# A change to a kernel

A Trainium2 kernel in raw Bass. Each change is traced through the code before it is run; then its result is given, and at the end why.

## The inputs

From the reference program:

~~~python
kernel_name = 'mk_decoder_preln_d1_seqx_r8_6a9439'
~~~

The reference program's inputs, by name, type and shape:

~~~text
x: float32 [4, 256, 128]
ctx_1024: float32 [4, 64, 128]
L0_attn_w_qkv: float32 [128, 384]
L0_attn_ln_w: float32 [128]
L0_attn_w_proj: float32 [128, 128]
L0_xattn_ln_gamma: float32 [128]
L0_xattn_ln_beta: float32 [128]
L0_xattn_w_q: float32 [128, 1024]
L0_xattn_w_kv: float32 [128, 2048]
L0_xattn_w_out: float32 [1024, 128]
L0_xattn_b_out: float32 [128]
L0_xattn_gate: float32 [1]
L0_ffn_router_w: float32 [16, 128]
L0_ffn_bias: float32 [16]
L0_ffn_gate_w: float32 [16, 128, 128]
L0_ffn_up_w: float32 [16, 128, 128]
L0_ffn_down_w: float32 [16, 128, 128]
L0_ffn_sh_gate_w: float32 [128, 256]
L0_ffn_sh_up_w: float32 [128, 256]
L0_ffn_sh_down_w: float32 [256, 128]
~~~

## The kernel

This version passes the check below. Parts that the changes do not touch are left out, as marked.

~~~python
from contextlib import ExitStack
import concourse.bass as bass
from concourse import mybir
F32 = mybir.dt.float32
F32R = mybir.dt.float32r
ALU = mybir.AluOpType
ACT = mybir.ActivationFunctionType
AX = mybir.AxisListType
P = 128
QUAD = 32
def decoder_layer(
    nc: bass.Bass,
    x_in: bass.AP,
    ctx_in: bass.AP,
    w_qkv: bass.AP,
    ln_w: bass.AP,
    w_proj: bass.AP,
    gamma: bass.AP,
    beta: bass.AP,
    w_q: bass.AP,
    w_kv: bass.AP,
    w_out: bass.AP,
# ... lines 23 to 33 left out
):
    B, T, D = x_in.shape
    NT = B * T // P
    TPB = T // P
    LS = 32
    HD = 8
    H1 = D // HD
    NR = 4
    NG = P // LS
    HR = H1 // NR
    VA = HR * (HD + 1)
    CTX = ctx_in.shape[1]
    INNER = w_q.shape[1]
    DH = 64
    H2 = INNER // DH
    NPAIR = H2 // 2
    E, _, F = gate_w.shape
    NSH = sh_gate_w.shape[1] // F
    NE = E + NSH
    NGRP = 4
    EPG = E // NGRP
    TOPK = 4
    CHUNK = 512
    NCH = B * T // CHUNK
    TPC = CHUNK // P
    RING = 4
    SPREAD = 8
    LN_EPS = 1e-5
    RMS_EPS = 1e-6
    NEG = -3.0e38
    assert D == P and F == P and CTX == 64 and HR == 4 and NR * QUAD == P and LS == QUAD
    with ExitStack() as ctx:
        def sb(name, shape, dt=F32):
            return ctx.enter_context(nc.sbuf_tensor(name, shape, dt))
        def sem(name):
            return ctx.enter_context(nc.semaphore(name))
        wide = ctx.enter_context(nc.psum_tensor("banks", [P, 8, 512], F32))
# ... lines 71 to 164 left out
        comb_rows = nc.dram_tensor("comb_rows", [E, B * T], F32, kind="Internal").ap()
# ... lines 166 to 227 left out
        res1_s = sem("residual1")
        f_ready = sem("fold_ready")
        f_copied = sem("fold_copied")
        S2_s = sem("scores2")
        mx2_s = sem("max2")
        sub2_s = sem("sub2")
        p2_s = sem("exp2")
        sum2_s = sem("sum2")
        rs2_s = sem("rs2")
        pn2_s = sem("p2_normed")
        p2T_s = sem("p2_transposed")
        p2Tc_s = sem("p2T_copied")
        o2_s = sem("out2")
        res2_s = sem("residual2")
        wsplit_hi = sem("w_hi")
        wsplit_lo = sem("w_lo")
        x3T_s = sem("x3T_copied")
        x3hi_s = sem("x3hi")
        x3lo_s = sem("x3lo")
        lg_s = sem("logits")
        eneg_s = sem("exp_logits")
        route = sem("route_step")
        comb_s = sem("combine_ready")
        h_s = sem("h_done")
        u_s = sem("u_done")
        sil_s = sem("silu_done")
        g_s = sem("act_done")
        dsplit_hi = sem("down_hi")
        dsplit_lo = sem("down_lo")
        combTp_s = sem("combine_transposed")
        combT_s = sem("combT_copied")
        dn_full_l = sem("dn_full_loaded")
        rows_s = sem("combine_rows_written")
        spread_l = [sem(f"combine_spread{i}") for i in range(SPREAD)]
        scale_s = sem("act_scaled")
        scale_early = sem("act_scaled_by_vector")
        ahi_s = sem("act_hi")
        alo_s = sem("act_lo")
        plo_s = sem("act_lo_by_pool")
        ysum_s = sem("sum_copied")
        ysumT_s = sem("sum_transposed")
        y_s = sem("down_done")
        acc_s = sem("accumulated")
        XA = [bank[n] for n in (0, 1, 6, 7)]
        XB = [bank[n] for n in (2, 3, 4, 5)]
        PV, P1T = bank[4], bank[5]
        FOLD = 6
        OUT2 = bank[4]
        PT2 = [bank[5], bank[6]]
        T1 = bank[7]
        XN2COL, X3COL, LGCOL, RWCOL = 0, 2 * P, 3 * P, 3 * P
        YTCOL, PROJCOL = NR * VA, NR * VA + P
        DOWN_SPLITS = {0: range(0, 5), 1: range(5, 9)}
        UNITS = [("sh", 0, 0), ("sh", 1, 0), ("ex", 0, 0), ("sh", 0, 1), ("sh", 1, 1)]
        UNITS += [("ex", e, 0) for e in range(1, RING)] + [("ex", e, 1) for e in range(RING)]
        UNITS += [("ex", e, c) for e in range(RING, E) for c in range(NCH)]
        NK = len(UNITS)
        NS = NK - NCH
        ROUTED = [k for k in range(NS) if UNITS[k][0] == "ex"]
        DOWNS = [0, 1, 3, 4, 2] + list(range(5, NS))
        place = {k: n for n, k in enumerate(DOWNS)}
        WHOLE = [0, 1, 3, 4, 2, 5, 6, 7, 8, 9, 10, 11]
        PARTED = [k for k in DOWNS if k not in WHOLE]
        BY_POOL = []
        BY_DVE = [k for k in PARTED if k not in BY_POOL]
        def chunk(k):
            return UNITS[k][2]
        def weight_no(k):
            kind, e, c = UNITS[k]
            return e if kind == "sh" else NSH + e
        def uses_over(n):
            return max(k for k in range(NK) if weight_no(k) == n) + 1
        def act_of(k):
            return act[:, k % 8, :] if k % 8 < 4 else act_more[:, k % 8 - 4, :]
        def units_of_chunk(c):
            return [k for k in DOWNS if chunk(k) == c]
        def wait_scaled(engine, j):
            if j < RING:
                engine.wait_ge(scale_early, j + 1)
            else:
                engine.wait_ge(scale_s, j - RING + 1)
        def wait_rest(engine, k):
            if k in WHOLE:
                if k in ROUTED:
                    wait_scaled(engine, ROUTED.index(k))
                else:
                    engine.wait_ge(g_s, k + 1)
            elif k in BY_POOL:
                engine.wait_ge(plo_s, BY_POOL.index(k) + 1)
            else:
                engine.wait_ge(alo_s, BY_DVE.index(k) + 1)
        SUM = [bank[5], bank[6]]
        SUMT = [bank[7], bank[4]]
        LAST_BANKS = ((0, 0, 1, 1), (2, 3, 5, 6))
        units_before = [("ctx", 0), ("wq", 0), ("kv", 0), ("kv", 1)]
        units_at = {
            0: ([("kv", 2)], [("kv", 3)]),
            1: ([("A", 0)], [("kv", 4)]),
            2: ([("kv", 5)], [("A", 1)]),
            3: ([("kv", 6)], [("A", 2)]),
            4: ([("kv", 7)], [("A", 3)]),
            5: ([("VW", 0)], []),
            6: ([("x2", 0)], [("VW", 1)]),
            7: ([("x2", 1)], [("VW", 2)]),
            8: ([("x2", 2)], [("VW", 3)]),
            9: ([("rw", 0)], []),
            10: ([("x2", 3)], []),
        }
        units = units_before + [u for i in sorted(units_at) for us in units_at[i] for u in us]
        unit_no = {u: n for n, u in enumerate(units)}
        STEPS = 2 * NT + 3
        def fold_banks(u):
            if u[0] == "ctx":
                return {7}
            if u[0] == "wq":
                return {4, 5}
            if u[0] == "kv":
                return {{0: 2, 1: 3, 3: 4}.get(u[1], FOLD)}
            if u[0] in ("x2", "rw"):
                return {FOLD + 1}
            return {FOLD, FOLD + 1}
        def copies_before(u, banks=None):
            n = unit_no[u]
            return max([m + 1 for m in range(n) if fold_banks(units[m]) & (banks or fold_banks(u))], default=0)
        def units_of(i, part):
            return units_at[i][part] if i in units_at else []
        block = ctx.enter_context(nc.Block())
        @block.sync
        def _(sp):
            xt = x_in.rearrange("b (n p) d -> b p n d", p=P)
            def load_expert(e, slot):
                ed = bass.ds(e, 1)
                sp.dma_start(gu_w[:, slot, 0, :], gate_w[ed].rearrange("e d f -> (e d) f")).then_inc(gu_l[slot], 16)
                sp.dma_start(gu_w[:, slot, 1, :], up_w[ed].rearrange("e d f -> (e d) f")).then_inc(gu_l[slot], 16)
# ... lines 362 to 384 left out
            def load_next(n):
                sp.wait_ge(wsplit_lo, n - RING + 1)
                load_expert(n - NSH, n % RING)
            def spread_combine(j):
                k = ROUTED[j]
                e, c = UNITS[k][1], chunk(k)
                sp.wait_ge(rows_s, 16 * (c + 1))
                if j >= SPREAD:
                    wait_scaled(sp, j - SPREAD)
                sp.dma_start(spread[:, j % SPREAD, :],
                             comb_rows[e, c * CHUNK:(c + 1) * CHUNK].partition_broadcast(P)).then_inc(spread_l[j % SPREAD], 16)
            def write_rows(c):
                sp.wait_ge(combT_s, c + 1)
                sp.dma_start(comb_rows[:, c * CHUNK:(c + 1) * CHUNK], combT[:, c * CHUNK:(c + 1) * CHUNK]).then_inc(rows_s, 16)
# ... lines 399 to 421 left out
            sp.wait_ge(stored, 16 * NT)
        def norm_p2(engine, t):
            engine.wait_ge(rs2_s, t + 1)
            engine.tensor_tensor(p2[:, t % 4, :, :], p2[:, t % 4, :, :],
                                 rs2[:, t % 2, :].unsqueeze(2).to_broadcast([P, H2, CTX]), ALU.mult).then_inc(pn2_s, 1)
        def scale_act(engine, j):
            k = ROUTED[j]
            engine.wait_ge(g_s, k + 1)
            engine.wait_ge(spread_l[j % SPREAD], 16 * (j // SPREAD + 1))
            engine.tensor_tensor(act_of(k), act_of(k), spread[:, j % SPREAD, :], ALU.mult).then_inc(
                scale_early if j < RING else scale_s, 1)
        @block.gpsimd
        def _(pool):
            def norm_scale(n, t, scale, eps):
                pool.wait_ge(mv_s[n], t + 1)
                pool.tensor_scalar(ve[:, n, t, :], mv[:, n, t, 1:2], scale, eps, ALU.mult, ALU.add).then_inc(ve_s[n], 1)
                pool.tensor_scalar(nmean[:, n, t, :], mv[:, n, t, 0:1], -1.0, 0.0,
                                   ALU.mult, ALU.add).then_inc(nm_s[n], 1)
                pool.wait_ge(ve_s[n], t + 1)
                pool.tensor_tensor(rstd[:, n, t, :], ve[:, n, t, :], half[:, 0:1], ALU.pow).then_inc(rstd_s[n], 1)
            def norm_apply(n, t, dst):
                pool.wait_ge(rstd_s[n], t + 1)
                if n == 2 and t >= 2:
                    pool.wait_ge(xT_s[n], t - 1)
                pool.wait_ge(nm_s[n], t + 1)
                pool.tensor_scalar(dst, x[:, t, :], nmean[:, n, t, :], rstd[:, n, t, :],
                                   ALU.add, ALU.mult).then_inc(xn_s[n], 1)
# ... lines 449 to 462 left out
            def norm_scale_pair(p):
                pool.wait_ge(mv_s[0], 2 * (p + 1))
                pool.tensor_scalar(ve[:, 0, 2 * p:2 * p + 2, :], mv[:, 0, 2 * p:2 * p + 2, 1:2], 1.0, LN_EPS,
                                   ALU.mult, ALU.add).then_inc(ve_s[0], 1)
                pool.wait_ge(ve_s[0], p + 1)
                pool.tensor_tensor(rstd[:, 0, 2 * p:2 * p + 2, :], ve[:, 0, 2 * p:2 * p + 2, :],
                                   half[:, 0:1].unsqueeze(1).to_broadcast([P, 2, 1]), ALU.pow).then_inc(rstd_s[0], 1)
            def rms(p):
                pool.wait_ge(ss_s, p + 1)
                pool.tensor_scalar(ms[:, p, :], ss[:, p, :], 1.0 / D, RMS_EPS, ALU.mult, ALU.add).then_inc(ms_s, 1)
                pool.wait_ge(ms_s, p + 1)
                pool.tensor_tensor(rqk[:, p, :, :].rearrange("p a n -> p (a n)"), ms[:, p, :],
                                   half[:, 0:1].to_broadcast([P, 4]), ALU.pow).then_inc(rqk_s, 1)
            def causal_mask():
                pool.wait_ge(rqk_s, 2)
                for g in range(NG):
                    q = causal4[QUAD * g:QUAD * (g + 1), :, :]
                    pool.affine_select(out=q, in_=q, compare_op=ALU.is_ge, fill=NEG, base=0,
                                       pattern=[[0, HR], [-1, LS]], channel_multiplier=1).then_inc(const_r, 1)
                    pool.wait_ge(const_r, g + 1)
            def value_ones():
                pool.wait_ge(vbd_zero, 2)
                pool.wait_ge(rqk_s, 3)
                for h in range(HR):
                    pool.memset(vbd[QUAD * h:QUAD * (h + 1), :, :, :, h, HD:HD + 1], 1.0).then_inc(vbd_one, 1)
                    pool.wait_ge(vbd_one, h + 1)
            def late_constants():
                pool.memset(keep[:, :, 0:1], 0.0).then_inc(late_r, 1)
            def bias_times_gate():
                pool.wait_ge(row_l, 16)
                pool.wait_ge(tg_r, 1)
                pool.tensor_scalar(biasrow[:, :], row[:, :], tgate[0:CTX, :], 0.0, ALU.mult, ALU.add).then_inc(bias_g, 1)
            def add_bias():
                pool.wait_ge(bias_g, 1)
                pool.wait_ge(f_copied, unit_no[("VW", 0)] + 1)
                pool.tensor_tensor(vo_fold[0:CTX, 0, :, :], vo_fold[0:CTX, 0, :, :],
                                   biasrow[:, :].unsqueeze(1).to_broadcast([CTX, B, D]), ALU.add).then_inc(bias_in, 1)
            def split_down(m):
                if m == 0:
                    pool.wait_ge(dn_l, 32)
                ws = slice(2 * m, min(2 * m + 2, NE - 1))
                pool.tensor_tensor(dn_hi[:, ws, :], dn_w[:, ws, :],
                                   zero_col[:, 0:ws.stop - ws.start].unsqueeze(2).to_broadcast([P, ws.stop - ws.start, D]),
                                   ALU.add).then_inc(dsplit_hi, 1)
                pool.wait_ge(dsplit_hi, m + 1)
                pool.tensor_tensor(dn_lo[:, ws, :], dn_w[:, ws, :], dn_hi[:, ws, :].bitcast(F32),
                                   ALU.subtract).then_inc(dsplit_lo, 1)
            def rest_act(k):
                m = PARTED.index(k)
                pool.wait_ge(ahi_s, m + 1)
                pool.tensor_tensor(act_lo[:, m % 3, :], act_of(k), act_hi[:, m % 3, :].bitcast(F32),
                                   ALU.subtract).then_inc(plo_s, 1)
            def split_weights(n, slot, turn):
                pool.wait_ge(gu_l[slot], turn * 32 + 32)
                pool.tensor_tensor(gu_hi[:, slot, :, :], gu_w[:, slot, :, :],
                                   zero_col[:, :].unsqueeze(2).to_broadcast([P, 2, F]), ALU.add).then_inc(wsplit_hi, 1)
                pool.wait_ge(wsplit_hi, n + 1)
                pool.tensor_tensor(gu_lo[:, slot, :, :], gu_w[:, slot, :, :], gu_hi[:, slot, :, :].bitcast(F32),
                                   ALU.subtract).then_inc(wsplit_lo, 1)
            norm_scale_pair(0)
            norm_scale_pair(1)
            norm_scale_pair(2)
            rms(0)
            norm_scale_pair(3)
            rms(1)
            causal_mask()
            rms(2)
            value_ones()
            rms(3)
            late_constants()
            for i in range(STEPS):
                if 2 <= i < NT + 2:
                    norm_scale(1, i - 2, 1.0 + LN_EPS, LN_EPS * LN_EPS)
                    norm_apply(1, i - 2, xn2[:, i - 2, :])
                if 3 <= i < 3 + RING:
                    split_weights(i - 3, i - 3, 0)
                for m in DOWN_SPLITS.get(i, ()):
                    split_down(m)
                if i == 3 + RING - 1:
                    bias_times_gate()
                if i == NT - 1:
                    add_bias()
                if i == NT:
                    norm_p2(pool, 0)
                if NT + 3 <= i < 2 * NT + 3:
                    norm_scale(2, i - NT - 3, 1.0, LN_EPS)
                    norm_apply(2, i - NT - 3, xn3[:, (i - NT - 3) % 2, :])
                if NT + 2 <= i < 2 * NT:
                    norm_p2(pool, i - NT - 1)
            def rest_weights(n):
                pool.wait_ge(wsplit_hi, n + 1)
                pool.tensor_tensor(gu_lo[:, n % RING, :, :], gu_w[:, n % RING, :, :], gu_hi[:, n % RING, :, :].bitcast(F32),
                                   ALU.subtract).then_inc(wsplit_lo, 1)
            rest_weights(4)
            rest_weights(5)
            rest_weights(6)
            rest_weights(7)
            scale_act(pool, 4)
            scale_act(pool, 5)
            rest_weights(8)
            scale_act(pool, 6)
            rest_weights(9)
            scale_act(pool, 7)
            for j in range(8, len(ROUTED)):
                scale_act(pool, j)
                if j >= 10 and j % 2 == 0 and (j + 10) // 2 < NE:
                    rest_weights((j + 10) // 2)
        @block.scalar
        def _(sc):
            def copy_xnT(p):
                sc.wait_ge(xT_s[0], p + 1)
                sc.copy(xnT[:, p, :], XA[p][:, 0:2 * P]).then_inc(xnT_s, 1)
            def square(p):
                sc.wait_ge(qk_s, p + 1)
                if p >= 2:
                    sc.wait_ge(ss_s, p - 1)
                sc.activation(sq[:, p % 2, :, :, :].rearrange("p a n d -> p (a n d)"), XB[p], ACT.Square).then_inc(sq_s, 1)
            def copy_q(p):
                sc.copy(q_raw[:, p, :, :], XB[p].rearrange("p (a n d) -> p a n d", a=2, n=2)[:, :, 0, :]).then_inc(q_s, 1)
            def copy_qT(p):
                sc.wait_ge(qTp_s, p + 1)
                sc.copy(qT[:, p, :], XA[p][:, 0:2 * P]).then_inc(qT_s, 1)
            def copy_v(p):
                sc.wait_ge(v_s, p + 1)
                if p == 0:
                    sc.wait_ge(vbd_zero, 2)
                for h in range(HR):
                    hs = slice(QUAD * h, QUAD * (h + 1))
                    last = sc.copy(vbd[hs, 2 * p:2 * p + 2, :, :, h, 0:HD].rearrange("p t g r d -> p (t g r) d"),
                                   XA[p][hs, 2 * P:4 * P].rearrange("p (c d) -> p c d", d=HD))
                last.then_inc(vbd_s, 1)
            def gate_tanh():
                sc.wait_ge(rowb_l, 32)
                sc.activation(tgate[:, :], rowb[:, E:E + 1], ACT.Tanh).then_inc(tg_r, 1)
            def exp1(t):
                sc.wait_ge(sub1_s, t + 1)
                if t >= 2:
                    sc.wait_ge(p1T_s, t - 1)
                sc.activation(p1[:, t % 2, :], s1[:, t % 2, :, :].rearrange("p r k -> p (r k)"),
                              ACT.Exp).then_inc(p1_s, 1)
            def copy_p1T(t):
                sc.wait_ge(p1T_s, t + 1)
                if t >= 2:
                    sc.wait_ge(y1_s, t - 1)
                sc.copy(p1T[:, t % 2, :, :].rearrange("p r q -> p (r q)"), P1T).then_inc(p1Tc_s, 1)
            def copy_yT(t):
                sc.wait_ge(yTp_s, t + 1)
                if t >= 2:
                    sc.wait_ge(o1_s, t - 1)
                sc.copy(yT[:, t % 2, :], PV[:, YTCOL:YTCOL + P]).then_inc(yT_s, 1)
# ... lines 613 to 647 left out
            def exp2(t):
                p = p2[:, t % 4, :, :].rearrange("p h k -> p (h k)")
                sc.wait_ge(sub2_s, t + 1)
                sc.activation(p, p, ACT.Exp).then_inc(p2_s, 1)
            def copy_p2T(t):
                for n in range(2):
                    sc.wait_ge(p2T_s, 2 * t + n + 1)
                    if t >= 1:
                        sc.wait_ge(o2_s, t)
                    sc.copy(p2T[:, 4 * n:4 * n + 4, :].rearrange("p j q -> p (j q)"), PT2[n]).then_inc(p2Tc_s, 1)
            def silu(k):
                sc.wait_ge(h_s, k + 1)
                if k >= 2:
                    sc.wait_ge(g_s, k - 1)
                sc.activation(sil[:, k % 2, :], bank[2 * (k % 2)], ACT.Silu).then_inc(sil_s, 1)
            def round_weights(n):
                sc.wait_ge(gu_l[n % RING], n // RING * 32 + 32)
                sc.wait_ge(u_s, uses_over(n - RING))
                sc.copy(gu_hi[:, n % RING, :, :].rearrange("p w f -> p (w f)"),
                        gu_w[:, n % RING, :, :].rearrange("p w f -> p (w f)")).then_inc(wsplit_hi, 1)
            def round_act(k):
                if k in ROUTED:
                    wait_scaled(sc, ROUTED.index(k))
                else:
                    sc.wait_ge(g_s, k + 1)
                m = PARTED.index(k)
                if m >= 3:
                    sc.wait_ge(y_s, place[PARTED[m - 3]] + 1)
                sc.copy(act_hi[:, m % 3, :], act_of(k)).then_inc(ahi_s, 1)
            def copy_combT(c):
                sc.wait_ge(combTp_s, c + 1)
                sc.copy(combT[:, c * CHUNK:(c + 1) * CHUNK], bank[4][0:E, :]).then_inc(combT_s, 1)
            def copy_sum(c):
                sc.wait_ge(y_s, place[units_of_chunk(c)[-1]] + 1)
                sc.copy(ysum[:, c, :], SUM[c]).then_inc(ysum_s, 1)
            def copy_x3T(t):
                sc.wait_ge(xT_s[2], t + 1)
                if t >= 2:
                    sc.wait_ge(x3lo_s, t - 1)
                    sc.wait_ge(lg_s, t - 1)
                sc.copy(x3T[:, t % 2, :], T1[:, X3COL:X3COL + P]).then_inc(x3T_s, 1)
                sc.wait_ge(x3T_s, t + 1)
                sc.copy(x3hi[:, t * P:(t + 1) * P], x3T[:, t % 2, :]).then_inc(x3hi_s, 1)
            early, late = slice(0, TPC), slice(TPC, NT)
            def exp_logits(ts):
                sc.wait_ge(lg_s, ts.stop)
                sc.activation(eneg[:, ts, :].rearrange("p t e -> p (t e)"), T1[:, LGCOL + ts.start * E:LGCOL + ts.stop * E],
                              ACT.Exp, scale=-1.0).then_inc(eneg_s, 1)
# ... lines 696 to 724 left out
            for i in range(NT):
                if i >= 1:
                    copy_p1T(i - 1)
                for u in units_of(i, 0):
                    copy_fold(u)
                exp1(i)
                for u in units_of(i, 1):
                    copy_fold(u, 0)
                if i >= 1:
                    copy_yT(i - 1)
                for u in units_of(i, 1):
                    copy_fold(u, 1)
                if i == 2:
                    gate_tanh()
            copy_p1T(NT - 1)
            for u in units_of(NT, 0):
                copy_fold(u)
            exp2(0)
            for u in units_of(NT, 1):
                copy_fold(u, 0)
            copy_yT(NT - 1)
            for u in units_of(NT, 1):
                copy_fold(u, 1)
            for i in range(NT + 1, 2 * NT):
                for u in units_of(i, 0):
                    copy_fold(u)
                if NT + 2 <= i:
                    copy_p2T(i - NT - 2)
                if NT + 3 <= i:
                    copy_x3T(i - NT - 3)
                exp2(i - NT)
                if i == 2 * NT - 2:
                    exp_logits(early)
            silu(0)
            silu(1)
            copy_p2T(NT - 2)
            copy_x3T(NT - 3)
            copy_p2T(NT - 1)
            copy_x3T(NT - 2)
            silu(2)
            copy_x3T(NT - 1)
            exp_logits(late)
            silu(3)
            silu(4)
            round_weights(4)
            copy_combT(0)
            silu(5)
            round_weights(5)
            silu(6)
            silu(7)
            silu(8)
            silu(9)
            copy_combT(1)
            round_weights(6)
            silu(10)
            round_weights(7)
            silu(11)
            round_weights(8)
            silu(12)
            round_weights(9)
            silu(13)
            silu(14)
            round_act(12)
            for k in range(15, NK - 1):
                silu(k)
                if k % 2 == 1 and (k + 5) // 2 < NE:
                    round_weights((k + 5) // 2)
                round_act(k - 2)
            round_act(NS - 1)
            silu(NK - 1)
            copy_sum(0)
            copy_sum(1)
            ot = out.rearrange("b (n p) d -> (b n) p d", p=P)
            for t in range(1, NT, 2):
                sc.wait_ge(acc_s, t // TPC + 2 + t)
                sc.dma_start(ot[t], x[:, t, :]).then_inc(stored, 16)
        @block.vector
        def _(dve):
            def norm_stats(n, t):
                dve.wait_ge((res1_s, res2_s)[n - 1], t + 1)
                dve.bn_stats(stats[:, n, t % 2, :], x[:, t, :]).then_inc(bn_s[n], 1)
                dve.wait_ge(bn_s[n], t + 1)
                dve.bn_aggr(mv[:, n, t, :], stats[:, n, t % 2, :]).then_inc(mv_s[n], 1)
            def norm_stats_pair(p):
                dve.wait_ge(x_in_s[p], 32 if p == 0 else 16)
                for t in (2 * p, 2 * p + 1):
                    dve.bn_stats(stats1[:, t, :], x[:, t, :]).then_inc(bn_s[0], 1)
                for t in (2 * p, 2 * p + 1):
                    dve.wait_ge(bn_s[0], t + 1)
                    dve.bn_aggr(mv[:, 0, t, :], stats1[:, t, :]).then_inc(mv_s[0], 1)
            def norm_apply_pair(p):
                dve.wait_ge(rstd_s[0], p + 1)
                for t in (2 * p, 2 * p + 1):
                    dve.tensor_scalar(xn1[:, t, :], x[:, t, :], mv[:, 0, t, 0:1], rstd[:, 0, t, :],
                                      ALU.subtract, ALU.mult).then_inc(xn_s[0], 1)
            def sum_squares(p):
                dve.wait_ge(sq_s, p + 1)
                dve.tensor_reduce(ss[:, p, :], sq[:, p % 2, :, :, :].rearrange("p a n d -> p (a n) d"), AX.X,
                                  ALU.add).then_inc(ss_s, 1)
            def head_mask():
                dve.wait_ge(headsel_r, 2)
                dve.tensor_reduce(hmask[:, :], headsel[:, :].rearrange("p (r h) -> p h r", r=NR), AX.X,
                                  ALU.add).then_inc(hm_r, 1)
                dve.wait_ge(lnw_l, 16)
                dve.wait_ge(hm_r, 1)
                dve.tensor_scalar(hmask[:, :], hmask[:, :], float(HD) ** -0.5, lnw_col[:, :],
                                  ALU.mult, ALU.mult).then_inc(hm_r, 1)
                dve.wait_ge(hm_r, 2)
                dve.tensor_scalar(hmask[:, :], hmask[:, :], lnw_col[:, :], None, ALU.mult).then_inc(hm_r, 1)
            def normalize_k(p):
                dve.wait_ge(rqk_s, p + 1)
                dve.wait_ge(q_s, p + 1)
                dve.tensor_tensor(kn[:, p, :, :], XB[p].rearrange("p (a n d) -> p a n d", a=2, n=2)[:, :, 1, :],
                                  rqk[:, p, :, 1:2].to_broadcast([P, 2, D]), ALU.mult).then_inc(kn_s, 1)
            def build_kbd(p):
                dve.wait_ge(kTp_s, p + 1)
                if p == 0:
                    dve.wait_ge(hm_r, 3)
                for a in range(2):
                    dve.tensor_tensor(kbd[:, 2 * p + a, :, :, :],
                                      XB[p][:, a * P:(a + 1) * P].rearrange("p (g k) -> p g k", g=NG).unsqueeze(2)
                                      .to_broadcast([P, NG, HR, LS]),
                                      hmask[:, :].unsqueeze(1).unsqueeze(3).to_broadcast([P, NG, HR, LS]),
                                      ALU.mult).then_inc(kbd_s, 1)
            def mask1(t):
                dve.wait_ge(S1_s, t + 1)
                if t == 0:
                    dve.wait_ge(const_r, NG)
                if t >= 2:
                    dve.wait_ge(p1_s, t - 1)
                dve.scalar_tensor_tensor(out=s1[:, t % 2, :, :], in0=wide[:, 0:NR, 0:P],
                                         scalar=rqk[:, t // 2, t % 2, 0:1],
                                         in1=causal4[:, :, :].rearrange("p h k -> p (h k)").unsqueeze(1)
                                         .to_broadcast([P, NR, HR * LS]),
                                         op0=ALU.mult, op1=ALU.add).then_inc(sm1_s, 1)
            def max1_sub(t):
                s = s1[:, t % 2, :, :].rearrange("p r (h k) -> p (r h) k", k=LS)
                dve.wait_ge(sm1_s, t + 1)
                dve.tensor_reduce(mx1[:, t % 2, :], s, AX.X, ALU.max).then_inc(mx1_s, 1)
                dve.wait_ge(mx1_s, t + 1)
                dve.tensor_tensor(s, s, mx1[:, t % 2, :].unsqueeze(2).to_broadcast([P, H1, LS]),
                                  ALU.subtract).then_inc(sub1_s, 1)
            def norm_y(t):
                y = PV[:, 0:NR * VA].rearrange("p (h d) -> p h d", d=HD + 1)
                dve.wait_ge(y1_s, t + 1)
                dve.reciprocal(rs1[:, t % 2, :], y[:, :, HD]).then_inc(rs1_s, 1)
                dve.wait_ge(rs1_s, t + 1)
                if t >= 2:
                    dve.wait_ge(yTp_s, t - 1)
                dve.tensor_tensor(yn[:, t % 2, :, :], y[:, :, 0:HD],
                                  rs1[:, t % 2, :].unsqueeze(2).to_broadcast([P, H1, HD]), ALU.mult).then_inc(yn_s, 1)
            def residual1(t):
                dve.wait_ge(o1_s, t + 1)
                dve.tensor_tensor(x[:, t, :], PV[:, PROJCOL:PROJCOL + P], x[:, t, :], ALU.add).then_inc(res1_s, 1)
            def softmax2_max(t):
                s = wide[:, 2 * (t % 2):2 * (t % 2) + 2, :].rearrange("p b (h k) -> p (b h) k", k=CTX)
                dve.wait_ge(S2_s, t + 1)
                if t >= 2:
                    dve.wait_ge(sub2_s, t - 1)
                dve.tensor_reduce(mx2[:, t % 2, :], s, AX.X, ALU.max).then_inc(mx2_s, 1)
                dve.wait_ge(mx2_s, t + 1)
                if t >= 4:
                    dve.wait_ge(p2T_s, 2 * (t - 3))
                dve.tensor_tensor(p2[:, t % 4, :, :], s,
                                  mx2[:, t % 2, :].unsqueeze(2).to_broadcast([P, H2, CTX]),
                                  ALU.subtract).then_inc(sub2_s, 1)
            def softmax2_sum(t):
                dve.wait_ge(p2_s, t + 1)
                dve.tensor_reduce(sum2[:, t % 2, :], p2[:, t % 4, :, :], AX.X, ALU.add).then_inc(sum2_s, 1)
                dve.wait_ge(sum2_s, t + 1)
                if t >= 2:
                    dve.wait_ge(pn2_s, t - 1)
                dve.reciprocal(rs2[:, t % 2, :], sum2[:, t % 2, :]).then_inc(rs2_s, 1)
                if t == NT - 1:
                    dve.wait_ge(pn2_s, t)
                    norm_p2(dve, t)
            def residual2(t):
                dve.wait_ge(o2_s, t + 1)
                dve.wait_ge(xn_s[1], t + 1)
                dve.tensor_tensor(x[:, t, :], OUT2[:, 0:D], x[:, t, :], ALU.add).then_inc(res2_s, 1)
            def split_x3(t):
                dve.wait_ge(x3hi_s, t + 1)
                dve.tensor_tensor(x3lo[:, t * P:(t + 1) * P], x3T[:, t % 2, :],
                                  x3hi[:, t * P:(t + 1) * P].bitcast(F32), ALU.subtract).then_inc(x3lo_s, 1)
            step = [0]
            def then(ins):
                step[0] += 1
                ins.then_inc(route, 1)
                dve.wait_ge(route, step[0])
            def views(ts):
                return (r_g[:, n, ts, :] for n in range(4))
            by_group = "p t (g a) -> p t g a"
            def group_scores(ts):
                dve.wait_ge(eneg_s, 1 if ts.start == 0 else 2)
                gs, rank, gsel, pen = views(ts)
                ev = [P, ts.stop - ts.start, E]
                dve.wait_ge(late_r, 1)
                dve.wait_ge(rowb_l, 32)
                then(dve.tensor_scalar(r_a[:, ts, :], eneg[:, ts, :], 1.0, None, ALU.add))
                then(dve.reciprocal(score[:, ts, :], r_a[:, ts, :]))
                then(dve.tensor_tensor(biased[:, ts, :], score[:, ts, :],
                                       rowb[:, 0:E].unsqueeze(1).to_broadcast(ev), ALU.add))
                quads = biased[:, ts, :].rearrange(by_group, g=NGRP)
                sums = pair_sums[:, ts, :, :]
                n_tiles = ts.stop - ts.start
                dve.tensor_tensor(sums[:, :, :, 0:3], quads[:, :, :, 1:4],
                                  quads[:, :, :, 0:1].to_broadcast([P, n_tiles, NGRP, 3]), ALU.add).then_inc(route, 1)
                dve.tensor_tensor(sums[:, :, :, 3:5], quads[:, :, :, 2:4],
                                  quads[:, :, :, 1:2].to_broadcast([P, n_tiles, NGRP, 2]), ALU.add).then_inc(route, 1)
                step[0] += 2
                then(dve.tensor_tensor(sums[:, :, :, 5], quads[:, :, :, 2], quads[:, :, :, 3], ALU.add))
                then(dve.tensor_reduce(gs, sums, AX.X, ALU.max))
            def choose_groups(ts):
                gs, rank, gsel, pen = views(ts)
                n_tiles = ts.stop - ts.start
                gg = [P, n_tiles, NGRP, NGRP]
                other = gs.unsqueeze(2).to_broadcast(gg)
                own = gs.unsqueeze(3).to_broadcast(gg)
                beats = cmp_a[:, ts, :, :]
                then(dve.tensor_tensor(beats, other, own, ALU.is_gt))
                dve.tensor_tensor(beats[:, :, 2:4, 0:2], other[:, :, 2:4, 0:2], own[:, :, 2:4, 0:2],
                                  ALU.is_ge).then_inc(route, 1)
                step[0] += 1
                for g in (1, 3):
                    ins = dve.tensor_tensor(beats[:, :, g, g - 1], gs[:, :, g - 1], gs[:, :, g], ALU.is_ge)
                    ins.then_inc(route, 1)
                    step[0] += 1
                dve.wait_ge(route, step[0])
                then(dve.tensor_reduce(rank, beats, AX.X, ALU.add))
                dve.tensor_scalar(pen, rank, 1.5, -1.0, ALU.is_ge, ALU.mult).then_inc(route, 1)
                step[0] += 1
                then(dve.tensor_scalar(gsel, rank, 1.5, None, ALU.is_lt))
                gsel_e = gsel.unsqueeze(3).to_broadcast([P, n_tiles, NGRP, EPG])
                masked = r_a[:, ts, :].rearrange(by_group, g=NGRP)
                then(dve.tensor_tensor(masked, biased[:, ts, :].rearrange(by_group, g=NGRP), gsel_e, ALU.mult))
                then(dve.tensor_tensor(masked, masked, pen.unsqueeze(3).to_broadcast([P, n_tiles, NGRP, EPG]), ALU.add))
            def choose_experts(ts):
# ... lines 962 to 977 left out
            def expert_weights(ts):
                ev = [P, ts.stop - ts.start, E]
                then(dve.scalar_tensor_tensor(out=r_c[:, ts, :], in0=r_c[:, ts, :], scalar=TOPK + 0.5, in1=biased[:, ts, :],
                                              op0=ALU.is_lt, op1=ALU.mult))
                then(dve.tensor_tensor(r_b[:, ts, :], r_b[:, ts, :], r_c[:, ts, :], ALU.add))
                then(dve.tensor_tensor(r_b[:, ts, :], r_b[:, ts, :], score[:, ts, :], ALU.mult))
                then(dve.tensor_reduce(wsum[:, ts], r_b[:, ts, :], AX.X, ALU.add))
                then(dve.tensor_scalar(wsum[:, ts], wsum[:, ts], 1e-20, 1.0 / 2.5, ALU.add, ALU.mult))
                then(dve.reciprocal(wsum[:, ts], wsum[:, ts]))
                dve.tensor_tensor(combine[:, ts, :], r_b[:, ts, :], wsum[:, ts].unsqueeze(2).to_broadcast(ev),
                                  ALU.mult).then_inc(comb_s, 1)
            def multiply(k):
                dve.wait_ge(sil_s, k + 1)
                dve.wait_ge(u_s, k + 1)
                if k >= 8 and k - 8 in WHOLE:
                    dve.wait_ge(y_s, place[k - 8] + 1)
                elif k >= 8:
                    wait_rest(dve, k - 8)
                dve.tensor_tensor(act_of(k), sil[:, k % 2, :], bank[2 * (k % 2) + 1], ALU.mult).then_inc(g_s, 1)
            def rest_act(k):
                m = PARTED.index(k)
                dve.wait_ge(ahi_s, m + 1)
                dve.tensor_tensor(act_lo[:, m % 3, :], act_of(k), act_hi[:, m % 3, :].bitcast(F32),
                                  ALU.subtract).then_inc(alo_s, 1)
# ... lines 1002 to 1039 left out
            residual1(NT - 1)
            norm_stats(1, NT - 1)
            for i in range(NT + 2, 2 * NT):
                if NT + 3 <= i:
                    residual2(i - NT - 3)
                    norm_stats(2, i - NT - 3)
                softmax2_max(i - NT)
                softmax2_sum(i - NT - 1)
                if NT + 3 <= i:
                    split_x3(i - NT - 3)
            residual2(NT - 3)
            norm_stats(2, NT - 3)
            softmax2_sum(NT - 1)
            dve.wait_ge(zeroed, 6)
            group_scores(early)
            split_x3(NT - 3)
            residual2(NT - 2)
            norm_stats(2, NT - 2)
            multiply(0)
            choose_groups(early)
            residual2(NT - 1)
            norm_stats(2, NT - 1)
            split_x3(NT - 2)
            multiply(1)
            multiply(2)
            split_x3(NT - 1)
            choose_experts(early)
            expert_weights(early)
            def add_sum(c):
                dve.wait_ge(ysumT_s, c + 1)
                xs = x[:, c * TPC:(c + 1) * TPC, :].rearrange("p t d -> p (t d)")
                dve.tensor_tensor(xs, SUMT[c], xs, ALU.add).then_inc(acc_s, 1)
            def accumulate(k):
                c, e = chunk(k), UNITS[k][1]
                for m in range(TPC):
                    t = c * TPC + m
                    dve.wait_ge(y_s, NS + c * TPC + (m // 2 * 2 + 2 if c == 0 else m + 1))
                    if m == 0:
                        dve.wait_ge(acc_s, c * (TPC + 1) + 1)
                    y = bank[LAST_BANKS[c][m]]
                    y = y[:, m % 2 * D:(m % 2 + 1) * D] if c == 0 else y[:, 0:D]
                    dve.scalar_tensor_tensor(out=x[:, t, :], in0=y, scalar=combine[:, t, e:e + 1], in1=x[:, t, :],
                                             op0=ALU.mult, op1=ALU.add).then_inc(acc_s, 1)
            multiply(3)
            group_scores(late)
            multiply(4)
            choose_groups(late)
            multiply(5)
            multiply(6)
            choose_experts(late)
            multiply(7)
            expert_weights(late)
            scale_act(dve, 0)
            multiply(8)
            scale_act(dve, 1)
            scale_act(dve, 2)
            multiply(9)
            scale_act(dve, 3)
            for k in range(10, 13):
                multiply(k)
            multiply(13)
            multiply(14)
            rest_act(12)
            for k in range(15, NK - 1):
                multiply(k)
                rest_act(k - 2)
            rest_act(NS - 1)
            multiply(NK - 1)
            for k in range(NS, NK):
                add_sum(chunk(k))
                accumulate(k)
        @block.tensor
        def _(pe):
            def keep_busy(times, where):
                for _ in range(times):
                    pe.transpose(where[:, 0:P], ident[:, :], ident[:, :])
            def transpose_xn1(p):
                pe.wait_ge(xn_s[0], 2 * (p + 1))
                if p == 3:
                    pe.wait_ge(f_copied, unit_no[("ctx", 0)] + 1)
                for a in range(2):
                    last = pe.transpose(XA[p][:, a * P:(a + 1) * P], xn1[:, 2 * p + a, :], ident[:, :])
                last.then_inc(xT_s[0], 1)
            def project_qk(p):
                if p == 0:
                    pe.wait_ge(wqkv_l, 16)
                pe.wait_ge(xnT_s, p + 1)
                if p == 2:
                    pe.wait_ge(f_copied, unit_no[("wq", 0)] + 1)
                for a in range(2):
                    last = pe.matmul(XB[p][:, 2 * a * D:2 * (a + 1) * D], xnT[:, p, a * P:(a + 1) * P],
                                     wqkv_sb[:, 0:2 * D], start=True, stop=True)
                last.then_inc(qk_s, 1)
            def transpose_q(p):
                pe.wait_ge(q_s, p + 1)
                for a in range(2):
                    last = pe.transpose(XA[p][:, a * P:(a + 1) * P], q_raw[:, p, a, :], ident[:, :])
                last.then_inc(qTp_s, 1)
            def project_v(p):
                pe.wait_ge(qT_s, p + 1)
                for a in range(2):
                    for h in range(HR):
                        wv = wqkv_sb[:, 2 * D:3 * D].rearrange("p (r h d) -> p r h d", r=NR, h=HR)[:, :, h, :]
                        for g in range(NG):
                            tok = slice(a * P + LS * g, a * P + LS * (g + 1))
                            last = pe.matmul(XA[p][QUAD * h:QUAD * (h + 1), 2 * P + tok.start:2 * P + tok.stop],
                                             xnT[:, p, tok], wv, start=True, stop=True)
                last.then_inc(v_s, 1)
            def transpose_k(p):
                pe.wait_ge(kn_s, p + 1)
                for a in range(2):
                    last = pe.transpose(XB[p][:, a * P:(a + 1) * P], kn[:, p, a, :], ident[:, :])
                last.then_inc(kTp_s, 1)
            def transpose_xn3(t):
                pe.wait_ge(xn_s[2], t + 1)
                if t == 0:
                    pe.wait_ge(f_copied, len(units))
                else:
                    pe.wait_ge(x3T_s, t)
                if t == TPC:
                    pe.wait_ge(eneg_s, 1)
                pe.transpose(T1[:, X3COL:X3COL + P], xn3[:, t % 2, :], ident[:, :]).then_inc(xT_s[2], 1)
            def scores1(t):
                p, a = t // 2, t % 2
                if t == 0:
# ... lines 1165 to 1179 left out
            def transpose_p1(t):
                pe.wait_ge(p1_s, t + 1)
                if t == 0:
                    pe.wait_ge(kbd_s, NT)
                else:
                    pe.wait_ge(p1Tc_s, t)
                for r in range(NR):
                    last = pe.transpose(P1T[:, r * P:(r + 1) * P], p1[:, t % 2, r * P:(r + 1) * P], ident[:, :])
                last.then_inc(p1T_s, 1)
# ... lines 1189 to 1203 left out
            def transpose_y(t):
                pe.wait_ge(yn_s, t + 1)
                pe.transpose(PV[:, YTCOL:YTCOL + P], yn[:, t % 2, :, :].rearrange("p h d -> p (h d)"),
                             ident[:, :]).then_inc(yTp_s, 1)
            def project_out(t):
                if t == 0:
                    pe.wait_ge(wproj_l, 16)
                pe.wait_ge(yT_s, t + 1)
                pe.matmul(PV[:, PROJCOL:PROJCOL + P], yT[:, t % 2, :], wproj_sb[:, :], start=True, stop=True).then_inc(o1_s, 1)
# ... lines 1213 to 1281 left out
            def transpose_p2(t):
                pe.wait_ge(pn2_s, t + 1)
                if t == 0:
                    pe.wait_ge(res1_s, NT)
# ... lines 1286 to 1294 left out
            def output2(t, half_no):
                b = t // TPB
                pe.wait_ge(p2Tc_s, 2 * t + half_no + 1)
                if half_no == 0 and t == 0:
                    pe.wait_ge(bias_in, 1)
                if half_no == 0 and t >= 1:
                    pe.wait_ge(res2_s, t)
                for j in range(half_no * NPAIR // 2, (half_no + 1) * NPAIR // 2):
                    last = pe.matmul(OUT2[:, 0:D], p2T[:, j, :], vo_fold[:, j, b, :],
                                     start=(j == 0), stop=(j == NPAIR - 1))
                if half_no == 1:
                    last.then_inc(o2_s, 1)
            def logits(t):
                pe.wait_ge(x3T_s, t + 1)
                pe.matmul(T1[:, LGCOL + t * E:LGCOL + (t + 1) * E], x3T[:, t % 2, :], rwT[:, :], start=True, stop=True).then_inc(lg_s, 1)
            def gate_up(k):
                c, slot = chunk(k), weight_no(k) % RING
                pe.wait_ge(wsplit_lo, weight_no(k) + 1)
                if k == 0 or k == 3:
                    pe.wait_ge(x3lo_s, TPC * (c + 1))
                if k < 2:
                    pe.wait_ge(sub2_s, NT - 1 + k)
                else:
                    pe.wait_ge(g_s, k - 1)
                cols = slice(c * CHUNK, (c + 1) * CHUNK)
                h, u = bank[2 * (k % 2)], bank[2 * (k % 2) + 1]
                pe.matmul(h, gu_lo[:, slot, 0, :], x3hi[:, cols], start=True, stop=False)
                pe.matmul(h, gu_hi[:, slot, 0, :], x3lo[:, cols], start=False, stop=False)
                pe.matmul(h, gu_hi[:, slot, 0, :], x3hi[:, cols], start=False, stop=True).then_inc(h_s, 1)
                pe.matmul(u, gu_lo[:, slot, 1, :], x3hi[:, cols], start=True, stop=False)
                pe.matmul(u, gu_hi[:, slot, 1, :], x3lo[:, cols], start=False, stop=False)
                pe.matmul(u, gu_hi[:, slot, 1, :], x3hi[:, cols], start=False, stop=True).then_inc(u_s, 1)
            def down(k):
                c, n = chunk(k), weight_no(k)
                wait_rest(pe, k)
                if k == 0:
                    pe.wait_ge(dsplit_lo, NE // 2)
                    pe.wait_ge(p2Tc_s, 2 * NT)
                    pe.wait_ge(dn_full_l, 48)
                first, last = k == units_of_chunk(c)[0], k == units_of_chunk(c)[-1]
                if k in WHOLE:
                    pe.matmul(SUM[c], dn_full[:, n, :], act_of(k), start=first, stop=last).then_inc(y_s, 1)
                else:
                    hi, lo = act_hi[:, PARTED.index(k) % 3, :], act_lo[:, PARTED.index(k) % 3, :]
                    pe.matmul(SUM[c], dn_lo[:, n, :], hi, start=first, stop=False)
                    pe.matmul(SUM[c], dn_hi[:, n, :], lo, start=False, stop=False)
                    pe.matmul(SUM[c], dn_hi[:, n, :], hi, start=False, stop=last).then_inc(y_s, 1)
            def transpose_combine(c):
                pe.wait_ge(comb_s, c + 1)
                if c == 0:
                    pe.wait_ge(res2_s, NT)
                else:
                    pe.wait_ge(combT_s, c)
                for m in range(TPC):
                    last = pe.transpose(bank[4][0:E, m * P:(m + 1) * P], combine[:, c * TPC + m, :], ident[:, :])
                last.then_inc(combTp_s, 1)
            def transpose_sum(c):
                pe.wait_ge(ysum_s, c + 1)
                if c == 0:
                    pe.wait_ge(eneg_s, 2)
                for m in range(TPC):
                    last = pe.transpose(SUMT[c][:, m * D:(m + 1) * D], ysum[:, c, m * P:(m + 1) * P], ident[:, :])
                last.then_inc(ysumT_s, 1)
            def down_last(k):
                c = chunk(k)
                pe.wait_ge(g_s, k + 1)
                if c == NCH - 1:
                    pe.wait_ge(ysum_s, NCH)
                for m in range(TPC):
                    y = bank[LAST_BANKS[c][m]]
                    y = y[:, m % 2 * D:(m % 2 + 1) * D] if c == 0 else y[:, 0:D]
                    pe.matmul(y, act_of(k)[:, m * P:(m + 1) * P], dn_full[:, NSH + RING, :], start=True,
                              stop=True).then_inc(y_s, 1)
# ... lines 1368 to 1391 left out
            project_v(2)
            transpose_q(3)
            scores1(0)
            transpose_k(3)
            project_v(3)
            for i in range(NT):
                if i >= 1:
                    transpose_p1(i - 1)
                if i >= 2:
                    project_out(i - 2)
                for u in units_of(i, 0):
                    fold(u)
                if i >= 1:
                    values1(i - 1)
                for u in units_of(i, 1):
                    fold(u)
                if i + 1 < NT:
                    scores1(i + 1)
                else:
                    scores2(0)
                if i >= 1:
                    transpose_y(i - 1)
            transpose_p1(NT - 1)
            project_out(NT - 2)
            scores2(1)
            for u in units_of(NT, 0):
                fold(u)
            values1(NT - 1)
            for u in units_of(NT, 1):
                fold(u)
            transpose_y(NT - 1)
            project_out(NT - 1)
            for u in units_of(NT + 1, 0):
                fold(u)
            scores2(2)
            for i in range(NT + 2, 2 * NT):
                if i + 1 < 2 * NT:
                    scores2(i + 1 - NT)
                for u in units_of(i, 0):
                    fold(u)
                if i == 2 * NT - 1:
                    gate_up(0)
                transpose_p2(i - NT - 2)
                if NT + 3 <= i:
                    transpose_xn3(i - NT - 3)
                output2(i - NT - 2, 0)
                output2(i - NT - 2, 1)
                if NT + 3 <= i:
                    logits(i - NT - 3)
            gate_up(1)
            transpose_p2(NT - 2)
            transpose_xn3(NT - 3)
            output2(NT - 2, 0)
            output2(NT - 2, 1)
            logits(NT - 3)
            transpose_p2(NT - 1)
            output2(NT - 1, 0)
            output2(NT - 1, 1)
            transpose_xn3(NT - 2)
            gate_up(2)
            logits(NT - 2)
            transpose_xn3(NT - 1)
            down(0)
            logits(NT - 1)
            gate_up(3)
            gate_up(4)
            down(1)
            transpose_combine(0)
            gate_up(5)
            down(3)
            gate_up(6)
            down(4)
            gate_up(7)
            gate_up(8)
            gate_up(9)
            transpose_combine(1)
            down(2)
            gate_up(10)
            down(5)
            down(6)
            gate_up(11)
            down(7)
            gate_up(12)
            gate_up(13)
            down(8)
            gate_up(14)
            down(9)
            down(10)
            gate_up(15)
            down(11)
            down(12)
            for k in range(16, NK):
                gate_up(k)
                down(k - 3)
            down(NS - 1)
            transpose_sum(0)
            down_last(NS)
            transpose_sum(1)
            down_last(NS + 1)
_INS = ["x", "ctx_1024", "L0_attn_w_qkv", "L0_attn_ln_w", "L0_attn_w_proj", "L0_xattn_ln_gamma", "L0_xattn_ln_beta",
        "L0_xattn_w_q", "L0_xattn_w_kv", "L0_xattn_w_out", "L0_xattn_b_out", "L0_xattn_gate", "L0_ffn_router_w",
        "L0_ffn_bias", "L0_ffn_gate_w", "L0_ffn_up_w", "L0_ffn_down_w", "L0_ffn_sh_gate_w", "L0_ffn_sh_up_w",
        "L0_ffn_sh_down_w"]
def kernel(**inputs):
    import numpy as _np
    import concourse.bacc as _bacc
    from concourse import mybir as _mybir
    from concourse.bass_utils import run_bass_kernel_spmd as _run
    nc = _bacc.Bacc("TRN2", target_bir_lowering=False, num_devices=1)
    arrays, args = {}, []
    for name in _INS:
        a = _np.ascontiguousarray(inputs[name])
        arrays[f"in_{name}_dram"] = a
        args.append(nc.dram_tensor(f"in_{name}_dram", a.shape, _mybir.dt.from_np(a.dtype), kind="ExternalInput").ap())
    out = nc.dram_tensor("out_dram", inputs["x"].shape, F32, kind="ExternalOutput").ap()
    decoder_layer(nc, *args, out)
    r = _run(nc, [arrays], core_ids=[0])
    return r.results[0]["out_dram"]
~~~

## The check

Each version is built for the chip and then run in the instruction-level simulator with its race detector on. The run must end, and the outputs must be finite and agree with the reference within bounds. A version can fail by a data race, a semaphore race, a deadlock, NaN or inf, wrong values, a read of memory that it has not written, or a refusal by the build. The simulator fills memory that was never written with NaN and refuses most reads of bytes that still belong to an earlier tile.

## Change 1, to the kernel above

~~~diff
--- before.py
+++ after.py
@@ -286,7 +286,7 @@
         ROUTED = [k for k in range(NS) if UNITS[k][0] == "ex"]
         DOWNS = [0, 1, 3, 4, 2] + list(range(5, NS))
         place = {k: n for n, k in enumerate(DOWNS)}
-        WHOLE = [0, 1, 3, 4, 2, 5, 6, 7, 8, 9, 10, 11]
+        WHOLE = [0, 1, 3, 4, 2, 5, 6, 7]
         PARTED = [k for k in DOWNS if k not in WHOLE]
         BY_POOL = []
         BY_DVE = [k for k in PARTED if k not in BY_POOL]
@@ -547,7 +547,7 @@
                 if NT + 3 <= i < 2 * NT + 3:
                     norm_scale(2, i - NT - 3, 1.0, LN_EPS)
                     norm_apply(2, i - NT - 3, xn3[:, (i - NT - 3) % 2, :])
-                if NT + 2 <= i < 2 * NT:
+                if NT + 2 <= i <= 2 * NT:
                     norm_p2(pool, i - NT - 1)
             def rest_weights(n):
                 pool.wait_ge(wsplit_hi, n + 1)
@@ -895,9 +895,6 @@
                 if t >= 2:
                     dve.wait_ge(pn2_s, t - 1)
                 dve.reciprocal(rs2[:, t % 2, :], sum2[:, t % 2, :]).then_inc(rs2_s, 1)
-                if t == NT - 1:
-                    dve.wait_ge(pn2_s, t)
-                    norm_p2(dve, t)
             def residual2(t):
                 dve.wait_ge(o2_s, t + 1)
                 dve.wait_ge(xn_s[1], t + 1)
@@ -1450,12 +1447,12 @@
             transpose_xn3(NT - 2)
             gate_up(2)
             logits(NT - 2)
+            down(0)
             transpose_xn3(NT - 1)
-            down(0)
+            down(1)
             logits(NT - 1)
             gate_up(3)
             gate_up(4)
-            down(1)
             transpose_combine(0)
             gate_up(5)
             down(3)
~~~

### Trace

1. Hunks in order.
- Hunk 1: `WHOLE` loses units 8, 9, 10, 11. They join `PARTED` and `BY_DVE`. This touches `wait_rest`, `multiply`, `down`, `round_act`, `rest_act`, the semaphores `ahi_s`, `alo_s`, `y_s`, and the slots `act_hi`/`act_lo` indexed `m % 3`.
- Hunk 2: the pool loop now also runs `norm_p2(pool, NT - 1)` at `i == 2 * NT`. It touches `p2`, `rs2`, `rs2_s`, `pn2_s`.
- Hunk 3: the vector engine's `norm_p2(dve, t)` for `t == NT - 1` and its wait `pn2_s >= t` are removed.
- Hunk 4: on PE, `down(0)` moves before `transpose_xn3(NT - 1)`, and `down(1)` moves before `logits(NT - 1)`. It touches `SUM[0]` (bank 5), `g_s`, `y_s`.

2. Sizes. `NGRP = 4`, quads of four and `pair_sums` over indices 0..3 give EPG = 4 and E = 16. `SUM` has two banks, so NCH = 2, TPC = 4 and NT = 8. UNITS holds 5 + 3 + 4 + 12·2 = 36 entries, so NK = 36 and NS = 34. `DOWNS = [0,1,3,4,2,5,...,33]`.

3. Hunk 1, list contents. Before: PARTED = 12..33, 22 entries, index of 12 is 0. After: PARTED = 8..33, 26 entries, index of 8 is 0, index of 12 is 4. With `BY_POOL = []`, BY_DVE equals PARTED.

4. Who increments `alo_s`? Only the vector `rest_act`. Its calls are unchanged: `rest_act(12)`, then `rest_act(k - 2)` for k = 15..34 (units 13..32), then `rest_act(NS - 1)` (33). That is 22 increments, and none for units 8..11. The scalar `round_act` is called for the same units, so `ahi_s` also ends at 22.

5. Can the first `rest_act` run? `rest_act(12)` has m = 4 and waits `dve.wait_ge(ahi_s, m + 1)`, which is `ahi_s >= 5`. The scalar `round_act(12)` has m = 4 >= 3, so it waits `y_s >= place[PARTED[1]] + 1 = place[9] + 1 = 10`. This needs `down(9)` to finish. `down(8)` precedes it on PE and calls `wait_rest(pe, 8)`. Unit 8 is no longer in WHOLE, so it waits `alo_s >= 1`.

6. Following the chain. PE at `down(8)` needs `alo_s >= 1`. That needs `rest_act(12)`, which needs `ahi_s >= 5`. The first increment of `ahi_s` comes from `round_act(12)`, which needs `y_s >= 10`. Before `down(8)` the PE has issued downs 0, 1, 3, 4, 2, 5, 6, 7, so `y_s` stops at 8. The cycle is closed on every schedule. PE also blocks the scalar engine earlier: `silu(14)` waits `h_s >= 15`, and `gate_up(14)` stands after `down(8)`. The vector engine stops at `multiply(14)` on `sil_s >= 15`. Even without the cycle, `down(33)` would need `alo_s >= 26` against 22 increments.

7. Does anything read unwritten `act_hi`/`act_lo` first? The matmuls of `down(8)` stand behind the unmet wait and never issue. `multiply(k)` for k − 8 in 0..7 keeps its `y_s` wait, and `multiply(16)` is never reached. No stale read comes from this hunk.

8. Hunks 2 and 3. STEPS = 19, so i = 16 is in range and gives `norm_p2(pool, 7)`. It waits `rs2_s >= 8` and follows `norm_apply(2, 5)`, which waits for `mv_s[2] >= 6`. The vector engine issues `norm_stats(2, 5)` and then `softmax2_sum(7)`, both before anything that needs `pn2_s >= 8`. Pool now makes all eight increments: t = 0 at i = 8, t = 1..7 at i = 10..16. `transpose_p2(7)` waits `pn2_s >= 8`. The removed wait only ordered the vector increment after the pool's. The slot `p2[:, 3]` was last read through `rs2_s >= 8`, and the previous `norm_p2(6)` uses slot 2. `norm_apply(2, 5)` waits `xT_s[2] >= 4`, which the PE loop meets. This place is closed. Part of `transpose_p2` is left out and is not judged.

9. Hunk 4, `down(0)`. It waits `g_s >= 1`, `dsplit_lo >= 9`, `p2Tc_s >= 16` and `dn_full_l >= 48`. `multiply(0)` and `copy_p2T(7)` both precede anything needing `transpose_xn3(7)`. Bank 5 is `PT2[0]`, and `p2Tc_s >= 16` orders its last reader before the write.

10. Hunk 4, `down(1)`. It waits `g_s >= 2`. `multiply(1)` follows `split_x3(6)`, which needs `copy_x3T(6)` and so `transpose_xn3(6)`, already issued. `gate_up(2)` stands earlier on PE and already waits `g_s >= 1`. `multiply(1)` does not depend on `logits(7)`. Units 0 and 1 are both chunk 0, `start` is set only on unit 0, and no other matmul writes bank 5 in between. The order of `y_s` increments stays 0, 1, 3, 4, 2, matching `place`. No cycle or conflict arises here.

11. Weighing. Hunks 2 to 4 close on printed waits. Hunk 1 leaves `down(8)` waiting on `alo_s >= 1`, whose only producer depends on `y_s >= 10` and on `gate_up(14)`, both behind that same wait. This is certain on every schedule, and no earlier fault appears in the printed lines. The forecast is a deadlock with PE stopped at `down(8)`.

Verdict before the run: it deadlocks (chance of passing: 2 in 100).

### Result

The version deadlocked.

~~~text
DeadlockException: Deadlock detected!
simulate(): machine quiescent with 11 timeline(s) still parked — deadlock:
  Core 0: DVE waits for ACT, ACT waits for PE, PE waits for DVE.
  Core 0: DVE is stuck at I-1679 (EventSemaphore, just before kernel.py:993): silu_done (Sem206) is 14 and must be >= 15. ACT I-962 (Activation, kernel.py:662) would add 1, but comes 1 instruction after I-961, where ACT is stuck; 21 more instructions would add to it.
  Core 0: ACT is stuck at I-961 (EventSemaphore, just before kernel.py:662): h_done (Sem204) is 14 and must be >= 15. PE I-2970 (Matmult, kernel.py:1320) would add 1, but comes 6 instructions after I-2963, where PE is stuck; 21 more instructions would add to it.
  Core 0: PE is stuck at I-2963 (Matmult, kernel.py:1336): act_lo (Sem225) is 0 and must be >= 1. DVE I-1682 (TensorTensor, kernel.py:997) would add 1, but comes 2 instructions after I-1679, where DVE is stuck; 21 more instructions would add to it.
  Core 0: SP is stuck at I-163 (DMACopy, kernel.py:360): w_lo (Sem196) is 10 and must be >= 11. PL I-528 (TensorTensor, kernel.py:554) would add 1, but comes 2 instructions after I-525, where PL is stuck; 7 more instructions would add to it.
  Core 0: PL is stuck at I-525 (EventSemaphore, just before kernel.py:431): act_done (Sem207) is 14 and must be >= 15. DVE I-1680 (TensorTensor, kernel.py:993) would add 1, but com
~~~

## Trying a fix

Steps 4 to 6 found it: PE I-2963 is `down(8)`, whose `act_lo` count of 0 misses 1, and the 21 further increments are units 13 to 33. The shortened `WHOLE` needs `round_act` and `rest_act` for units 8 to 11, before gates that follow their downs.

~~~diff
--- before.py
+++ after.py
@@ -783,6 +783,10 @@
             silu(12)
             round_weights(9)
+            round_act(8)
             silu(13)
+            round_act(9)
+            round_act(10)
             silu(14)
+            round_act(11)
             round_act(12)
             for k in range(15, NK - 1):
@@ -1095,6 +1099,10 @@
             for k in range(10, 13):
                 multiply(k)
+            rest_act(8)
             multiply(13)
+            rest_act(9)
+            rest_act(10)
             multiply(14)
+            rest_act(11)
             rest_act(12)
             for k in range(15, NK - 1):
~~~

`ahi_s` and `alo_s` now reach 26 in `PARTED` order. `round_act(8)` to `round_act(10)` use free slots; `round_act(11)` waits only for `down(8)`, and `round_act(12)` for `down(9)`, both reachable. Pool's scaling of units 8 to 11 needs `round_weights` up to 9, all issued earlier. `split_down` covers weights 2 to 5. The left-out order of SP's spreads and a race hidden behind the deadlock remain as risks, so passing is likely. Chance of passing: 88 in 100.

The patched version passed the check.

The run confirms the patch in the simulator; the patched version was not run on a chip. It cures the fault: units 8 to 11 stay out of `WHOLE` and now have their producers. Nothing of the change is given up, but no run tested hunks 2 to 4 alone. The forecast's "waits only for `down(8)`" is false: `round_act(11)` also waits `scale_s >= 4` through `wait_scaled`. The order of SP's spreads is left out, as the forecast says.

## Why change 1 failed

The code's own rule decides the case: for a unit outside `WHOLE` and `BY_POOL`, `wait_rest` waits on `alo_s`, which only the vector `rest_act` increments. In the original kernel units 8 to 11 were in `WHOLE`, so their downs waited only on `wait_scaled` and read `act_of(k)` directly.

A chip would hang too (not run): the Trainium skill, "Debugging Trainium Hangs", names unsatisfiable semaphore waits as a cause of hangs.

The trace in hindsight. Steps 5 and 6 decided it, and step 6 named the three stopping points of the cycle. The `y_s >= 10` wait of `round_act(12)` is a real second block, but the scalar engine never reached it. One detail of step 8 is false: the wait `mv_s[2] >= 6` stands in `norm_scale(2, 5)`, just before `norm_apply(2, 5)`, which itself waits on `rstd_s`, `xT_s` and `nm_s`. The conclusion of that step is unchanged. The message bears out the 22 increments of step 4. The patched version keeps hunks 2 to 4 and passes, which agrees with steps 8 to 10 in the simulator, the left-out lines of `transpose_p2` included.

To carry over. When a list that selects a unit's path is edited while the per-engine call sequences are written out by hand, count the producer calls on each engine against the highest wait value. Check also that each new producer stands before any instruction that depends on the waiting engine's later work.
